# A change to a kernel

A Trainium2 kernel in raw Bass. Each change is traced through the code before it is run; then its result is given, and at the end why.

## The inputs

The reference program's inputs, by name, type and shape:

~~~text
dense_ctx: float32 [2048, 16]
ids: int32 [2048, 32]
tbl_0: float32 [12500, 64]
tbl_1: float32 [1000, 64]
tbl_2: float32 [12500, 64]
tbl_3: float32 [1250, 64]
tbl_4: float32 [1250, 64]
tbl_5: float32 [12500, 64]
tbl_6: float32 [12500, 64]
tbl_7: float32 [12500, 64]
tbl_8: float32 [1250, 64]
tbl_9: float32 [1000, 64]
tbl_10: float32 [12500, 64]
tbl_11: float32 [12500, 64]
tbl_12: float32 [1000, 64]
tbl_13: float32 [1250, 64]
tbl_14: float32 [125000, 64]
tbl_15: float32 [12500, 64]
tbl_16: float32 [12500, 64]
tbl_17: float32 [1250, 64]
tbl_18: float32 [12500, 64]
tbl_19: float32 [1250, 64]
tbl_20: float32 [1000, 64]
tbl_21: float32 [125000, 64]
tbl_22: float32 [1000, 64]
tbl_23: float32 [12500, 64]
tbl_24: float32 [1250, 64]
tbl_25: float32 [1000, 64]
tbl_26: float32 [12500, 64]
tbl_27: float32 [1000, 64]
tbl_28: float32 [1250, 64]
tbl_29: float32 [12500, 64]
tbl_30: float32 [12500, 64]
tbl_31: float32 [12500, 64]
W_top1: float32 [272, 512]
b_top1: float32 [512]
W_top2: float32 [512, 256]
b_top2: float32 [256]
W_top3: float32 [256, 1]
L0_rec_kernel: float32 [64, 496, 64]
L0_rec_W: float32 [256, 496]
L0_rec_b: float32 [256]
~~~

## The kernel

This version passes the check below.

~~~python
from contextlib import ExitStack
import concourse.bass as bass
from concourse import mybir
NUM_FIELDS = 32
EMB = 64
BATCH = 2048
DENSE = 16
D1 = 256
H1 = 512
H2 = 256
P = 128
COLS = 512
DOUBLES = NUM_FIELDS // 2
CHUNK_TILES = (1, 3, 4, 4, 4)
CHUNKS = [(sum(CHUNK_TILES[:i]), tiles) for i, tiles in enumerate(CHUNK_TILES)]
NCHUNKS = len(CHUNKS)
assert sum(CHUNK_TILES) * P == BATCH
SLOTS = []
for _m in range(1, DOUBLES):
    SLOTS += [(_m, _j) for _j in range(_m)]
    if _m % 4 == 3:
        SLOTS += [(_m - 2, None), (_m, None)]
NSLOTS = len(SLOTS)
FIRST_SLOT = {m: SLOTS.index((m, 0)) for m in range(1, DOUBLES)}
SLOT_BLOCK = []
BLOCKS = []
for _m, _j in SLOTS:
    SLOT_BLOCK.append(len(BLOCKS))
    BLOCKS += [(_m, None, 0)] if _j is None else [(_m, _j, 0), (_m, _j, 1)]
NBLOCKS = len(BLOCKS)
NQUADS = NBLOCKS // 4
assert NBLOCKS == 248
GROUP_QUADS = 32
HALVES = 2
QUARTER = 32
NGROUPS = -(-NQUADS // GROUP_QUADS)
PHASE = 2
NPHASES = NSLOTS // PHASE
TURN_EVERY = 2
RING = 3
SUM_LAG = 2
PROD_BLOCKS = 16
PROD_QUADS = PROD_BLOCKS // 4
TURNS_AHEAD = 4
SPARE_AT = NQUADS - (NGROUPS - 1) * GROUP_QUADS
SPARE = 32 - SPARE_AT
assert HALVES * 4 * SPARE == DENSE
NSUMS = NGROUPS * HALVES
LAYER_TERMS = [NSUMS] * 4 + [4] * 2 + [2]
NOUTS = len(LAYER_TERMS)
H1_OUTS, H2_OUTS = 4, 6
FIRST_LAYER_PHASE = 4
K_PIECES = [(1, 3), (4, 5), (6, 7), (8, 9), (10, 11), (12, 13), (14, 14), (15, 15)]
def row_slots(m):
    return [s for s, (row, j) in enumerate(SLOTS) if row == m and j is not None]
def piece_range(piece):
    first, last = K_PIECES[piece]
    start = FIRST_SLOT[first]
    end = FIRST_SLOT[last + 1] if last + 1 < DOUBLES else NSLOTS
    return start, end
def piece_of(s):
    return next(n for n in range(len(K_PIECES)) if piece_range(n)[0] <= s < piece_range(n)[1])
def last_slot_of_double(j):
    return max(s for s, (m, p) in enumerate(SLOTS) if j in (m, p) or (p is None and j == m - 1))
LAST_SLOT = [last_slot_of_double(j) for j in range(DOUBLES)]
def pair_index(r, c):
    return r * NUM_FIELDS - r * (r + 1) // 2 + c - r - 1
def block_pairs(n):
    m, j, half = BLOCKS[n]
    if j is None:
        return (2 * m, 2 * m + 1), (2 * m - 2, 2 * m - 1)
    return (2 * j, 2 * m + half), (2 * j + 1, 2 * m + half)
def sum_rows():
    rows = [0] * (NSUMS * P)
    for n in range(NBLOCKS):
        quad = n // 4
        for half, pair in enumerate(block_pairs(n)):
            rows[(quad // GROUP_QUADS * HALVES + half) * P + n % 4 * 32 + quad % GROUP_QUADS] = pair_index(*pair)
    return rows
def quads_done(phase):
    if phase < 0:
        return 0
    if phase >= NPHASES - 1:
        return NQUADS
    return SLOT_BLOCK[(phase + 1) * PHASE] // 4
def program():
    steps = [("fold", 0, 0)]
    steps += [("turn", 0, j) for j in range(TURNS_AHEAD)]
    for i in range(NCHUNKS):
        for phase in range(NPHASES):
            steps += [("slot", i, s) for s in range(phase * PHASE, (phase + 1) * PHASE)]
            if i == 0:
                turned = [j for j in range(TURNS_AHEAD, DOUBLES) if FIRST_SLOT[j] // PHASE - 1 == phase]
            else:
                turn = TURNS_AHEAD + phase // TURN_EVERY
                turned = [turn] if phase % TURN_EVERY == TURN_EVERY - 1 and turn < DOUBLES else []
            steps += [("turn", i, j) for j in turned]
            turn = (phase - NPHASES) // TURN_EVERY + TURNS_AHEAD
            if i + 1 < NCHUNKS and phase % TURN_EVERY == TURN_EVERY - 1 and turn >= 0:
                steps.append(("turn", i + 1, turn))
            if phase < SUM_LAG and i > 0:
                late = range(quads_done(NPHASES - 1 + phase - SUM_LAG), quads_done(NPHASES + phase - SUM_LAG))
                steps += [("sum", i - 1, q) for q in late]
            done = range(quads_done(phase - SUM_LAG - 1), quads_done(phase - SUM_LAG))
            steps += [("sum", i, q) for q in done]
            k = (phase - FIRST_LAYER_PHASE) // TURN_EVERY
            if i > 0 and phase % TURN_EVERY == TURN_EVERY - 1 and 0 <= k < NOUTS:
                steps.append(("layer", i - 1, k))
    steps += [("sum", NCHUNKS - 1, q) for q in range(quads_done(NPHASES - 1 - SUM_LAG), NQUADS)]
    steps += [("layer", NCHUNKS - 1, k) for k in range(NOUTS)]
    return steps
PROGRAM = program()
RING_USES = [step for step in PROGRAM if step[0] in ("slot", "turn", "layer")]
RING_USE = {step: n for n, step in enumerate(RING_USES)}
TURN_USE = {step[1:]: n for n, step in enumerate(step for step in PROGRAM if step[0] == "turn")}
def ring_bank(kind, i, which):
    return 2 * (RING_USE[kind, i, which] % RING)
def wait(engine, semaphore, count):
    if count > 0:
        engine.wait_ge(semaphore, count)
def build(nc, tables, ids, dense_t, k_slots, w_cols, l0_b, w_top1, b_top1, w_top2, b_top2, w_top3, out):
    fp32 = mybir.dt.float32
    i32 = mybir.dt.int32
    u32 = mybir.dt.uint32
    ALU = mybir.AluOpType
    ACT = mybir.ActivationFunctionType
    with ExitStack() as ctx:
        def sb(name, shape, dt=fp32):
            return ctx.enter_context(nc.sbuf_tensor(name, shape, dt))
        def psum(name, shape):
            return ctx.enter_context(nc.psum_tensor(name, shape, fp32))
        def sem(name):
            return ctx.enter_context(nc.semaphore(name))
        k_sb = sb("k_sb", [P, NSLOTS, P])
        emb = sb("emb", [P, DOUBLES, 4, 2, EMB])
        emb_t = sb("emb_t", [P, DOUBLES, COLS])
        prod = sb("prod", [P, PROD_BLOCKS, COLS])
        ids_sb = sb("ids_sb", [P, BATCH // P, NUM_FIELDS], i32)
        ident = sb("ident", [P, P])
        row_sel = sb("row_sel", [P, 63])
        w_comb_sb = sb("w_comb_sb", [P, NSUMS, H1])
        b_comb_sb = sb("b_comb_sb", [P, H1 // P])
        w2_sb = sb("w2_sb", [P, H1 // P, H2])
        w3_sb = sb("w3_sb", [P, H2 // P])
        l0_b_sb = sb("l0_b_sb", [P, D1 // P])
        b1_sb = sb("b1_sb", [P, H1 // P])
        b2_sb = sb("b2_sb", [P, H2 // P])
        sums_sb = sb("sums_sb", [P, NSUMS, COLS])
        h1_sb = sb("h1_sb", [P, H1 // P, COLS])
        h2_sb = sb("h2_sb", [P, H2 // P, COLS])
        y_sb = sb("y_sb", [1, BATCH])
        w_cols_sb, w1_sb = h1_sb[:, 0:D1 // P, :], h1_sb[:, D1 // P:, :]
        bilinear = psum("bilinear", [P, 2 * RING, COLS])
        sums = psum("sums", [P, HALVES, COLS])
        s_ids = [sem(f"s_ids{n}") for n in range(2)]
        s_k = [sem(f"s_k{n}") for n in range(len(K_PIECES))]
        s_factors = sem("s_factors")
        s_weights = sem("s_weights")
        s_consts = sem("s_consts")
        s_ident = sem("s_ident")
        s_folded = sem("s_folded")
        s_folded_out = sem("s_folded_out")
        s_gathered = [sem(f"s_gathered{j}") for j in range(DOUBLES)]
        s_turned = sem("s_turned")
        s_emb_t = sem("s_emb_t")
        s_bilinear = sem("s_bilinear")
        s_prod = sem("s_prod")
        s_summed = sem("s_summed")
        s_sums_out = sem("s_sums_out")
        s_dense = sem("s_dense")
        s_layer = sem("s_layer")
        s_layer_out = sem("s_layer_out")
        s_stored = sem("s_stored")
        def cols(i):
            return CHUNKS[i][1] * P
        def gathered_count(i):
            return 32 * (CHUNKS[i][0] + CHUNKS[i][1])
        block = ctx.enter_context(nc.Block())
        @block.sync
        def _(sp):
            ids_by_tile = ids.rearrange("(t p) f -> p t f", p=P)
            first = CHUNK_TILES[0]
            sp.dma_start(ids_sb[:, 0:first, :], ids_by_tile[:, 0:first, :]).then_inc(s_ids[0], 16)
            for piece in range(len(K_PIECES)):
                start, end = piece_range(piece)
                sp.dma_start(k_sb[:, start:end, :], k_slots[:, start:end, :]).then_inc(s_k[piece], 16)
                if piece == 0:
                    sp.dma_start(ids_sb[:, first:, :], ids_by_tile[:, first:, :]).then_inc(s_ids[1], 16)
            for i in range(NCHUNKS):
                at = CHUNKS[i][0] * P
                sp.wait_ge(s_sums_out, (i + 1) * NSUMS)
                for b in range(8):
                    row = 32 * (b % 4) + SPARE_AT
                    sp.dma_start(sums_sb[row:row + SPARE, NSUMS - HALVES + b // 4, 0:cols(i)],
                                 dense_t[b * SPARE:(b + 1) * SPARE, at:at + cols(i)]).then_inc(s_dense, 16)
            sp.wait_ge(s_layer_out, NCHUNKS * NOUTS)
            sp.dma_start(out, y_sb[:]).then_inc(s_stored, 16)
            sp.wait_ge(s_stored, 16)
        @block.gpsimd
        def _(pool):
            pool.wait_ge(s_ids[0], 16)
            for i, (start, tiles) in enumerate(CHUNKS):
                if i == 1:
                    pool.wait_ge(s_consts, 1)
                    pool.wait_ge(s_ids[1], 16)
                for j in range(DOUBLES):
                    if i > 0:
                        pool.wait_ge(s_turned, TURN_USE[i - 1, j] + 1)
                    for f in (2 * j, 2 * j + 1):
                        for t in range(tiles):
                            nc.gpsimd.indirect_dma_start(
                                emb[:, j, t, f % 2, :], None, tables[f],
                                bass.IndirectOffsetOnAxis(ap=ids_sb[:, start + t, f:f + 1].bitcast(u32), axis=0),
                            ).then_inc(s_gathered[j], 16)
                    if i == 0 and j == 0:
                        pool.wait_ge(s_consts, 1)
                        nc.gpsimd.affine_select(out=ident[:], in_=ident[:], compare_op=ALU.not_equal, fill=1.0,
                                                base=0, pattern=[[-1, P]], channel_multiplier=1).then_inc(s_ident, 1)
        @block.scalar
        def _(act):
            factors = (
                (w_cols_sb, w_cols.rearrange("(k p) n -> p k n", p=P)),
                (w1_sb, w_top1[0:D1, :].rearrange("(k p) n -> p k n", p=P)),
                (l0_b_sb[:], l0_b),
                (b1_sb[:], b_top1),
            )
            for dst, src in factors:
                act.dma_start(dst, src).then_inc(s_factors, 16)
            weights = [
                (w2_sb[:], w_top2.rearrange("(g p) n -> p g n", p=P)),
                (w3_sb[:], w_top3),
                (b2_sb[:], b_top2),
            ]
            for b in range(8):
                row = 32 * (b % 4) + SPARE_AT
                weights.append((w_comb_sb[row:row + SPARE, NSUMS - HALVES + b // 4, :],
                                w_top1[D1 + b * SPARE:D1 + (b + 1) * SPARE, :]))
            for dst, src in weights:
                act.dma_start(dst, src).then_inc(s_weights, 16)
            def turn_out(i, j):
                act.wait_ge(s_turned, TURN_USE[i, j] + 1)
                if i > 0:
                    act.wait_ge(s_prod, (i - 1) * NSLOTS + LAST_SLOT[j] + 1)
                nc.scalar.activation(emb_t[:, j, 0:cols(i)], bilinear[:, ring_bank("turn", i, j), 0:cols(i)],
                                     ACT.Copy).then_inc(s_emb_t, 1)
            def group_out(i, g):
                act.wait_ge(s_summed, i * NQUADS + min(GROUP_QUADS * (g + 1), NQUADS))
                wait(act, s_layer, (i - 1) * NOUTS + H1_OUTS)
                for half in range(HALVES):
                    nc.scalar.activation(sums_sb[:, g * HALVES + half, 0:cols(i)], sums[:, half, 0:cols(i)],
                                         ACT.Copy).then_inc(s_sums_out, 1)
            def layer_out(i, k):
                n = cols(i)
                source = bilinear[:, ring_bank("layer", i, k), 0:n]
                act.wait_ge(s_layer, i * NOUTS + k + 1)
                if k < H1_OUTS:
                    nc.scalar.activation(h1_sb[:, k, 0:n], source, ACT.Relu,
                                         bias=b_comb_sb[:, k:k + 1]).then_inc(s_layer_out, 1)
                elif k < H2_OUTS:
                    m = k - H1_OUTS
                    nc.scalar.activation(h2_sb[:, m, 0:n], source, ACT.Relu,
                                         bias=b2_sb[:, m:m + 1]).then_inc(s_layer_out, 1)
                else:
                    at = CHUNKS[i][0] * P
                    nc.scalar.activation(y_sb[:, at:at + n], source[0:1, :], ACT.Copy).then_inc(s_layer_out, 1)
            for kind, i, which in PROGRAM:
                if kind == "turn":
                    turn_out(i, which)
                elif kind == "sum" and ((which + 1) % GROUP_QUADS == 0 or which == NQUADS - 1):
                    group_out(i, which // GROUP_QUADS)
                elif kind == "layer":
                    layer_out(i, which)
        @block.vector
        def _(dve):
            nc.vector.memset(ident[:], 0.0).then_inc(s_consts, 1)
            nc.vector.memset(row_sel[:], 0.0).then_inc(s_consts, 1)
            dve.wait_ge(s_consts, 2)
            nc.vector.memset(row_sel[:, 31:32], 1.0).then_inc(s_consts, 1)
            dve.wait_ge(s_factors, 16 * 4)
            dve.wait_ge(s_folded, 1)
            nc.vector.tensor_tensor(b_comb_sb[:], bilinear[:, NSUMS, 0:H1 // P], b1_sb[:], ALU.add).then_inc(s_folded_out, 1)
            for at, g in enumerate(reversed(range(NSUMS))):
                dve.wait_ge(s_folded, at + 2)
                if g >= NSUMS - HALVES:
                    parts_out = [slice(32 * b, 32 * b + SPARE_AT) for b in range(4)]
                else:
                    parts_out = [slice(0, P)]
                for rows in parts_out:
                    last = nc.vector.tensor_copy(w_comb_sb[rows, g, :], bilinear[rows, g, :])
                last.then_inc(s_folded_out, 1)
            def multiply(i, s):
                m, j = SLOTS[s]
                n = cols(i)
                g = i * NSLOTS + s
                bank = ring_bank("slot", i, s)
                quad = i * NQUADS + SLOT_BLOCK[s] // 4
                at = (i * NBLOCKS + SLOT_BLOCK[s]) % PROD_BLOCKS
                wait(dve, s_summed, quad - PROD_QUADS + 1)
                dve.wait_ge(s_bilinear, g + 1)
                if j is None:
                    nc.vector.tensor_tensor(prod[EMB:P, at, 0:n], bilinear[EMB:P, bank, 0:n],
                                            emb_t[EMB:P, m - 1, 0:n], ALU.mult)
                    last = nc.vector.tensor_tensor(prod[0:EMB, at, 0:n], bilinear[0:EMB, bank + 1, 0:n],
                                                   emb_t[0:EMB, m, 0:n], ALU.mult)
                else:
                    last = nc.vector.tensor_tensor(prod[:, at:at + 2, 0:n], bilinear[:, bank:bank + 2, 0:n],
                                                   emb_t[:, j:j + 1, 0:n].to_broadcast([P, 2, n]), ALU.mult)
                last.then_inc(s_prod, 1)
            for kind, i, which in PROGRAM:
                if kind == "slot":
                    multiply(i, which)
        @block.tensor
        def _(pe):
            def fold():
                pe.wait_ge(s_factors, 16 * 4)
                for m in range(H1 // P):
                    for k in range(D1 // P):
                        last = nc.tensor.matmul(bilinear[:, NSUMS, m:m + 1], w1_sb[:, k, m * P:(m + 1) * P],
                                                l0_b_sb[:, k:k + 1], start=k == 0, stop=k == D1 // P - 1)
                last.then_inc(s_folded, 1)
                for g in reversed(range(NSUMS)):
                    for k in range(D1 // P):
                        last = nc.tensor.matmul(bilinear[:, g, :], w_cols_sb[:, k, g * P:(g + 1) * P], w1_sb[:, k, :],
                                                start=k == 0, stop=k == D1 // P - 1)
                    last.then_inc(s_folded, 1)
                pe.wait_ge(s_consts, 3)
                pe.wait_ge(s_ident, 1)
                pe.wait_ge(s_folded_out, 1 + NSUMS)
            def ring_free(kind, i, which):
                use = RING_USE[kind, i, which] - RING
                if use < 0:
                    return
                kind, i, which = RING_USES[use]
                if kind == "slot":
                    pe.wait_ge(s_prod, i * NSLOTS + which + 1)
                elif kind == "turn":
                    pe.wait_ge(s_emb_t, TURN_USE[i, which] + 1)
                else:
                    pe.wait_ge(s_layer_out, i * NOUTS + which + 1)
            def turn(i, j):
                ring_free("turn", i, j)
                pe.wait_ge(s_gathered[j], gathered_count(i))
                for t in range(CHUNKS[i][1]):
                    last = nc.tensor.transpose(bilinear[:, ring_bank("turn", i, j), t * P:(t + 1) * P],
                                               emb[:, j, t, :, :], ident[:])
                last.then_inc(s_turned, 1)
            def slot(i, s):
                m, j = SLOTS[s]
                n = cols(i)
                bank = ring_bank("slot", i, s)
                if i == 0 and (s == 0 or piece_of(s) != piece_of(s - 1)):
                    pe.wait_ge(s_k[piece_of(s)], 16)
                if j == 0:
                    pe.wait_ge(s_emb_t, TURN_USE[i, m] + 1)
                ring_free("slot", i, s)
                low = m if j is not None else m - 1
                for row, double in ((0, low), (EMB, m)):
                    for col in range(0, P, QUARTER):
                        last = nc.tensor.matmul(bilinear[col:col + QUARTER, bank + row // EMB, 0:n],
                                                k_sb[row:row + EMB, s, col:col + QUARTER],
                                                emb_t[row:row + EMB, double, 0:n], start=True, stop=True,
                                                tile_position=(row, col))
                last.then_inc(s_bilinear, 1)
            def slot_of_block(n):
                return max(s for s in range(NSLOTS) if SLOT_BLOCK[s] <= n)
            def sum_quad(i, quad):
                n = cols(i)
                group, pos = divmod(quad, GROUP_QUADS)
                if pos == 0:
                    wait(pe, s_sums_out, i * NSUMS + group * HALVES)
                pe.wait_ge(s_prod, i * NSLOTS + slot_of_block(4 * quad + 3) + 1)
                at = (i * NBLOCKS + 4 * quad) % PROD_BLOCKS
                for half in range(HALVES):
                    rows = slice(half * EMB, (half + 1) * EMB)
                    for b in range(4):
                        last = nc.tensor.matmul(sums[32 * b:32 * b + 32, half, 0:n], row_sel[rows, 31 - pos:63 - pos],
                                                prod[rows, at + b, 0:n], start=pos == 0,
                                                stop=pos == GROUP_QUADS - 1 or quad == NQUADS - 1,
                                                tile_position=(half * EMB, 32 * b))
                last.then_inc(s_summed, 1)
            def layer(i, k):
                n = cols(i)
                if i == 0 and k == 0:
                    pe.wait_ge(s_weights, 16 * 11)
                ring_free("layer", i, k)
                if k < H1_OUTS:
                    pe.wait_ge(s_sums_out, (i + 1) * NSUMS)
                elif k < H2_OUTS:
                    pe.wait_ge(s_layer_out, i * NOUTS + H1_OUTS)
                else:
                    pe.wait_ge(s_layer_out, i * NOUTS + H2_OUTS)
                for term in range(LAYER_TERMS[k]):
                    if k < H1_OUTS:
                        if term == NSUMS - HALVES:
                            pe.wait_ge(s_dense, (i + 1) * (16 * 8))
                        weights, x = w_comb_sb[:, term, k * P:(k + 1) * P], sums_sb[:, term, 0:n]
                    elif k < H2_OUTS:
                        weights, x = w2_sb[:, term, (k - H1_OUTS) * P:(k - H1_OUTS + 1) * P], h1_sb[:, term, 0:n]
                    else:
                        weights, x = w3_sb[:, term:term + 1], h2_sb[:, term, 0:n]
                    last = nc.tensor.matmul(bilinear[0:weights.shape[1], ring_bank("layer", i, k), 0:n], weights, x,
                                            start=term == 0, stop=term == LAYER_TERMS[k] - 1)
                last.then_inc(s_layer, 1)
            for kind, i, which in PROGRAM:
                if kind == "fold":
                    fold()
                elif kind == "turn":
                    turn(i, which)
                elif kind == "slot":
                    slot(i, which)
                elif kind == "sum":
                    sum_quad(i, which)
                elif kind == "layer":
                    layer(i, which)
def kernel(**inputs):
    import numpy as np
    import concourse.bacc as bacc
    from concourse.bass_utils import run_bass_kernel_spmd
    nc = bacc.Bacc("TRN2", target_bir_lowering=False, num_devices=1)
    arrays = {}
    def give(name, a):
        a = np.ascontiguousarray(a)
        arrays[name] = a
        return nc.dram_tensor(name, a.shape, mybir.dt.from_np(a.dtype), kind="ExternalInput").ap()
    def columns(v):
        return np.asarray(v).reshape(-1, P).T
    tables = [give(f"table_{f}", inputs[f"tbl_{f}"]) for f in range(NUM_FIELDS)]
    ids = give("ids", inputs["ids"])
    dense_t = give("dense_t", np.asarray(inputs["dense_ctx"]).T)
    k = np.asarray(inputs["L0_rec_kernel"])
    operands = np.zeros((2, EMB, NSLOTS, 2, EMB), k.dtype)
    for s, (m, j) in enumerate(SLOTS):
        if j is None:
            operands[0, :, s, 1] = k[:, pair_index(2 * m - 2, 2 * m - 1), :].T
            operands[1, :, s, 0] = k[:, pair_index(2 * m, 2 * m + 1), :]
        else:
            for half in range(2):
                for r in range(2):
                    operands[half, :, s, r] = k[:, pair_index(2 * j + r, 2 * m + half), :]
    k_slots = give("k_slots", operands.reshape(P, NSLOTS, P))
    w_cols = give("w_cols", np.asarray(inputs["L0_rec_W"])[:, sum_rows()])
    l0_b = give("l0_b", columns(inputs["L0_rec_b"]))
    w_top1 = give("w_top1", inputs["W_top1"])
    b_top1 = give("b_top1", columns(inputs["b_top1"]))
    w_top2 = give("w_top2", inputs["W_top2"])
    b_top2 = give("b_top2", columns(inputs["b_top2"]))
    w_top3 = give("w_top3", columns(inputs["W_top3"]))
    out = nc.dram_tensor("out", (1, BATCH), mybir.dt.float32, kind="ExternalOutput").ap()
    build(nc, tables, ids, dense_t, k_slots, w_cols, l0_b, w_top1, b_top1, w_top2, b_top2, w_top3, out)
    r = run_bass_kernel_spmd(nc, [arrays], core_ids=[0])
    return np.asarray(r.results[0]["out"]).reshape(BATCH, 1)
~~~

## The check

Each version is built for the chip and then run in the instruction-level simulator with its race detector on. The run must end, and the outputs must be finite and agree with the reference within bounds. A version can fail by a data race, a semaphore race, a deadlock, NaN or inf, wrong values, a read of memory that it has not written, or a refusal by the build. The simulator fills memory that was never written with NaN and refuses most reads of bytes that still belong to an earlier tile. The race detector takes semaphore waits and drains, with what follows from them, as order. Queue order serves between TensorE's matmuls and transposes, except in the row-tile case below; on another engine it does not order a compute instruction's write after an earlier compute instruction's read, whatever the distance. It also counts as data races, when nothing orders them, two engines on one PSUM bank and 32-partition quadrant, reads included; two matmuls from different row tiles of one tiling mode into one bank and quadrant; and two Pool instructions in which different Q7 cores both read or both write the same 16 partitions, the cores being counted from each operand's start partition. A wait on an engine's compute instruction covers its earlier compute instructions. Most reads of SBUF or PSUM bytes last written under another tensor's name are refused, padding included.

## Change 1, to the kernel above

~~~diff
--- before.py
+++ after.py
@@ -15,13 +15,19 @@
 CHUNKS = [(sum(CHUNK_TILES[:i]), tiles) for i, tiles in enumerate(CHUNK_TILES)]
 NCHUNKS = len(CHUNKS)
 assert sum(CHUNK_TILES) * P == BATCH
-SLOTS = []
+BATCHED_FIELDS = 8
+BATCHED_DOUBLES = BATCHED_FIELDS // 2
+FIRST_BATCHED = 8
+BATCHED = BATCHED_FIELDS * 2 * (DOUBLES - FIRST_BATCHED)
+OPERANDS = []
 for _m in range(1, DOUBLES):
-    SLOTS += [(_m, _j) for _j in range(_m)]
+    OPERANDS += [(_m, _j) for _j in range(_m)]
     if _m % 4 == 3:
-        SLOTS += [(_m - 2, None), (_m, None)]
+        OPERANDS += [(_m - 2, None), (_m, None)]
+NOPERANDS = len(OPERANDS)
+FIRST_OPERAND = {m: OPERANDS.index((m, 0)) for m in range(1, DOUBLES)}
+SLOTS = [(m, j) for m, j in OPERANDS if m < FIRST_BATCHED or j is None or j >= BATCHED_DOUBLES]
 NSLOTS = len(SLOTS)
-FIRST_SLOT = {m: SLOTS.index((m, 0)) for m in range(1, DOUBLES)}
 SLOT_BLOCK = []
 BLOCKS = []
 for _m, _j in SLOTS:
@@ -29,37 +35,39 @@
     BLOCKS += [(_m, None, 0)] if _j is None else [(_m, _j, 0), (_m, _j, 1)]
 NBLOCKS = len(BLOCKS)
 NQUADS = NBLOCKS // 4
-assert NBLOCKS == 248
+assert NBLOCKS % 4 == 0 and 2 * NBLOCKS + BATCHED == 496
 GROUP_QUADS = 32
 HALVES = 2
 QUARTER = 32
 NGROUPS = -(-NQUADS // GROUP_QUADS)
-PHASE = 2
-NPHASES = NSLOTS // PHASE
-TURN_EVERY = 2
 RING = 3
-SUM_LAG = 2
-PROD_BLOCKS = 16
+SUM_LAG = 4
+PROD_BLOCKS = 12
 PROD_QUADS = PROD_BLOCKS // 4
+BATCH_PRODS = 3
 TURNS_AHEAD = 4
-SPARE_AT = NQUADS - (NGROUPS - 1) * GROUP_QUADS
+TURN_EVERY = 4
+FIRST_LAYER = 8
+LAYER_EVERY = 4
+FIRST_BATCH_AFTER = 20
+REDUCE_LAG = 2
+BATCHED_AT = NQUADS - (NGROUPS - 1) * GROUP_QUADS
+BATCHED_ROWS = BATCHED // (HALVES * 4)
+SPARE_AT = BATCHED_AT + BATCHED_ROWS
 SPARE = 32 - SPARE_AT
-assert HALVES * 4 * SPARE == DENSE
+assert HALVES * 4 * SPARE == DENSE and BATCHED_ROWS % BATCHED_FIELDS == 0
 NSUMS = NGROUPS * HALVES
 LAYER_TERMS = [NSUMS] * 4 + [4] * 2 + [2]
 NOUTS = len(LAYER_TERMS)
 H1_OUTS, H2_OUTS = 4, 6
-FIRST_LAYER_PHASE = 4
 K_PIECES = [(1, 3), (4, 5), (6, 7), (8, 9), (10, 11), (12, 13), (14, 14), (15, 15)]
-def row_slots(m):
-    return [s for s, (row, j) in enumerate(SLOTS) if row == m and j is not None]
 def piece_range(piece):
     first, last = K_PIECES[piece]
-    start = FIRST_SLOT[first]
-    end = FIRST_SLOT[last + 1] if last + 1 < DOUBLES else NSLOTS
+    start = FIRST_OPERAND[first]
+    end = FIRST_OPERAND[last + 1] if last + 1 < DOUBLES else NOPERANDS
     return start, end
-def piece_of(s):
-    return next(n for n in range(len(K_PIECES)) if piece_range(n)[0] <= s < piece_range(n)[1])
+def piece_of_row(m):
+    return next(n for n, (first, last) in enumerate(K_PIECES) if first <= m <= last)
 def last_slot_of_double(j):
     return max(s for s, (m, p) in enumerate(SLOTS) if j in (m, p) or (p is None and j == m - 1))
 LAST_SLOT = [last_slot_of_double(j) for j in range(DOUBLES)]
@@ -70,49 +78,80 @@
     if j is None:
         return (2 * m, 2 * m + 1), (2 * m - 2, 2 * m - 1)
     return (2 * j, 2 * m + half), (2 * j + 1, 2 * m + half)
+def batched_row(m, c):
+    half, n = divmod(((m - FIRST_BATCHED) * 2 + c) * BATCHED_FIELDS, 4 * BATCHED_ROWS)
+    return half, n // BATCHED_ROWS * 32 + BATCHED_AT + n % BATCHED_ROWS
 def sum_rows():
     rows = [0] * (NSUMS * P)
     for n in range(NBLOCKS):
         quad = n // 4
         for half, pair in enumerate(block_pairs(n)):
             rows[(quad // GROUP_QUADS * HALVES + half) * P + n % 4 * 32 + quad % GROUP_QUADS] = pair_index(*pair)
+    for m in range(FIRST_BATCHED, DOUBLES):
+        for c in range(2):
+            half, row = batched_row(m, c)
+            for r in range(BATCHED_FIELDS):
+                rows[(NSUMS - HALVES + half) * P + row + r] = pair_index(r, 2 * m + c)
     return rows
-def quads_done(phase):
-    if phase < 0:
-        return 0
-    if phase >= NPHASES - 1:
-        return NQUADS
-    return SLOT_BLOCK[(phase + 1) * PHASE] // 4
+def units(i):
+    tiles = CHUNKS[i][1]
+    batches = [(m, t) for m in range(FIRST_BATCHED, DOUBLES) for t in range(tiles)]
+    after = SLOTS.index((FIRST_BATCHED, BATCHED_DOUBLES)) if i == 0 else FIRST_BATCH_AFTER
+    order, done = [], 0
+    for s in range(NSLOTS):
+        order.append(("slot", i, s))
+        while done < len(batches) and after + done * (NSLOTS - after) / len(batches) <= s:
+            order.append(("batch", i, batches[done]))
+            done += 1
+    order += [("batch", i, b) for b in batches[done:]]
+    return order
+def row_of(unit):
+    kind, i, which = unit
+    return SLOTS[which][0] if kind == "slot" else which[0]
+UNITS = [units(i) for i in range(NCHUNKS)]
+ALL_UNITS = [unit for order in UNITS for unit in order]
+FIRST_OF_ROW = [{m: next(u for u in order if row_of(u) == m) for m in range(1, DOUBLES)} for order in UNITS]
+def last_slot_of_quad(quad):
+    return max(s for s in range(NSLOTS) if SLOT_BLOCK[s] <= 4 * quad + 3)
 def program():
     steps = [("fold", 0, 0)]
     steps += [("turn", 0, j) for j in range(TURNS_AHEAD)]
-    for i in range(NCHUNKS):
-        for phase in range(NPHASES):
-            steps += [("slot", i, s) for s in range(phase * PHASE, (phase + 1) * PHASE)]
-            if i == 0:
-                turned = [j for j in range(TURNS_AHEAD, DOUBLES) if FIRST_SLOT[j] // PHASE - 1 == phase]
-            else:
-                turn = TURNS_AHEAD + phase // TURN_EVERY
-                turned = [turn] if phase % TURN_EVERY == TURN_EVERY - 1 and turn < DOUBLES else []
-            steps += [("turn", i, j) for j in turned]
-            turn = (phase - NPHASES) // TURN_EVERY + TURNS_AHEAD
-            if i + 1 < NCHUNKS and phase % TURN_EVERY == TURN_EVERY - 1 and turn >= 0:
+    sums, reduces = [], []
+    for at, (kind, i, which) in enumerate(ALL_UNITS):
+        steps.append((kind, i, which))
+        if kind == "slot":
+            quads = [q for q in range(NQUADS) if last_slot_of_quad(q) == which]
+            sums += [(at + SUM_LAG, ("sum", i, q)) for q in quads]
+            if which == NSLOTS - 1:
+                sums.append((at + SUM_LAG + 6, ("join", i, 0)))
+            if i > 0 and which % TURN_EVERY == TURN_EVERY - 1 and TURNS_AHEAD + which // TURN_EVERY < DOUBLES:
+                steps.append(("turn", i, TURNS_AHEAD + which // TURN_EVERY))
+            turn = (which - NSLOTS) // TURN_EVERY + TURNS_AHEAD
+            if i + 1 < NCHUNKS and which % TURN_EVERY == TURN_EVERY - 1 and turn >= 0:
                 steps.append(("turn", i + 1, turn))
-            if phase < SUM_LAG and i > 0:
-                late = range(quads_done(NPHASES - 1 + phase - SUM_LAG), quads_done(NPHASES + phase - SUM_LAG))
-                steps += [("sum", i - 1, q) for q in late]
-            done = range(quads_done(phase - SUM_LAG - 1), quads_done(phase - SUM_LAG))
-            steps += [("sum", i, q) for q in done]
-            k = (phase - FIRST_LAYER_PHASE) // TURN_EVERY
-            if i > 0 and phase % TURN_EVERY == TURN_EVERY - 1 and 0 <= k < NOUTS:
+            k = (which - FIRST_LAYER) // LAYER_EVERY
+            if i > 0 and which % LAYER_EVERY == LAYER_EVERY - 1 and 0 <= k < NOUTS:
                 steps.append(("layer", i - 1, k))
-    steps += [("sum", NCHUNKS - 1, q) for q in range(quads_done(NPHASES - 1 - SUM_LAG), NQUADS)]
+        else:
+            reduces += [(at + REDUCE_LAG * (half + 1), ("reduce", i, (*which, half))) for half in range(HALVES)]
+        if i == 0:
+            ahead = ALL_UNITS[at + 1:at + 4]
+            steps += [("turn", 0, row_of(u)) for u in ahead[-1:] if u[1] == 0 and row_of(u) >= TURNS_AHEAD
+                      and FIRST_OF_ROW[0][row_of(u)] == u]
+        while reduces and reduces[0][0] <= at:
+            steps.append(reduces.pop(0)[1])
+        while sums and sums[0][0] <= at:
+            steps.append(sums.pop(0)[1])
+    steps += [step for at, step in reduces] + [step for at, step in sums]
     steps += [("layer", NCHUNKS - 1, k) for k in range(NOUTS)]
     return steps
 PROGRAM = program()
-RING_USES = [step for step in PROGRAM if step[0] in ("slot", "turn", "layer")]
+RING_USES = [step for step in PROGRAM if step[0] in ("slot", "batch", "turn", "layer")]
 RING_USE = {step: n for n, step in enumerate(RING_USES)}
 TURN_USE = {step[1:]: n for n, step in enumerate(step for step in PROGRAM if step[0] == "turn")}
+BATCH_USE = {step[1:]: n for n, step in enumerate(step for step in PROGRAM if step[0] == "batch")}
+REDUCE_USE = {step[1:]: n for n, step in enumerate(step for step in PROGRAM if step[0] == "reduce")}
+BATCHES_TO = [sum(1 for i, b in BATCH_USE if i < chunk) for chunk in range(NCHUNKS + 1)]
 def ring_bank(kind, i, which):
     return 2 * (RING_USE[kind, i, which] % RING)
 def wait(engine, semaphore, count):
@@ -131,10 +170,13 @@
             return ctx.enter_context(nc.psum_tensor(name, shape, fp32))
         def sem(name):
             return ctx.enter_context(nc.semaphore(name))
-        k_sb = sb("k_sb", [P, NSLOTS, P])
-        emb = sb("emb", [P, DOUBLES, 4, 2, EMB])
+        k_sb = sb("k_sb", [P, NOPERANDS, P])
+        emb_first = sb("emb_first", [P, 2, 4, BATCHED_FIELDS, EMB])
+        emb = sb("emb", [P, DOUBLES - BATCHED_DOUBLES, 4, 2, EMB])
         emb_t = sb("emb_t", [P, DOUBLES, COLS])
         prod = sb("prod", [P, PROD_BLOCKS, COLS])
+        batch_prod = sb("batch_prod", [P, BATCH_PRODS, 2, COLS])
+        batch_sums = sb("batch_sums", [P, 4, HALVES, P])
         ids_sb = sb("ids_sb", [P, BATCH // P, NUM_FIELDS], i32)
         ident = sb("ident", [P, P])
         row_sel = sb("row_sel", [P, 63])
@@ -147,8 +189,8 @@
         b2_sb = sb("b2_sb", [P, H2 // P])
         sums_sb = sb("sums_sb", [P, NSUMS, COLS])
         h1_sb = sb("h1_sb", [P, H1 // P, COLS])
-        h2_sb = sb("h2_sb", [P, H2 // P, COLS])
-        y_sb = sb("y_sb", [1, BATCH])
+        h2_sb = sums_sb[:, 0:H2 // P, :]
+        y_sb = h1_sb[0:1, 0, :]
         w_cols_sb, w1_sb = h1_sb[:, 0:D1 // P, :], h1_sb[:, D1 // P:, :]
         bilinear = psum("bilinear", [P, 2 * RING, COLS])
         sums = psum("sums", [P, HALVES, COLS])
@@ -165,6 +207,10 @@
         s_emb_t = sem("s_emb_t")
         s_bilinear = sem("s_bilinear")
         s_prod = sem("s_prod")
+        s_batch = sem("s_batch")
+        s_batch_prod = sem("s_batch_prod")
+        s_reduced = sem("s_reduced")
+        s_joined = sem("s_joined")
         s_summed = sem("s_summed")
         s_sums_out = sem("s_sums_out")
         s_dense = sem("s_dense")
@@ -175,6 +221,10 @@
             return CHUNKS[i][1] * P
         def gathered_count(i):
             return 32 * (CHUNKS[i][0] + CHUNKS[i][1])
+        def fields_of(i, j, t):
+            if j < BATCHED_DOUBLES:
+                return emb_first[:, i % 2, t, 2 * j:2 * j + 2, :]
+            return emb[:, j - BATCHED_DOUBLES, t, :, :]
         block = ctx.enter_context(nc.Block())
         @block.sync
         def _(sp):
@@ -193,9 +243,9 @@
                     row = 32 * (b % 4) + SPARE_AT
                     sp.dma_start(sums_sb[row:row + SPARE, NSUMS - HALVES + b // 4, 0:cols(i)],
                                  dense_t[b * SPARE:(b + 1) * SPARE, at:at + cols(i)]).then_inc(s_dense, 16)
-            sp.wait_ge(s_layer_out, NCHUNKS * NOUTS)
-            sp.dma_start(out, y_sb[:]).then_inc(s_stored, 16)
-            sp.wait_ge(s_stored, 16)
+                sp.wait_ge(s_layer_out, (i + 1) * NOUTS)
+                sp.dma_start(out[:, at:at + cols(i)], y_sb[:, 0:cols(i)]).then_inc(s_stored, 16)
+            sp.wait_ge(s_stored, NCHUNKS * 16)
         @block.gpsimd
         def _(pool):
             pool.wait_ge(s_ids[0], 16)
@@ -204,12 +254,15 @@
                     pool.wait_ge(s_consts, 1)
                     pool.wait_ge(s_ids[1], 16)
                 for j in range(DOUBLES):
-                    if i > 0:
+                    if j >= BATCHED_DOUBLES and i > 0:
                         pool.wait_ge(s_turned, TURN_USE[i - 1, j] + 1)
+                    elif i > 1:
+                        pool.wait_ge(s_turned, TURN_USE[i - 2, j] + 1)
+                        pool.wait_ge(s_batch_prod, BATCHES_TO[i - 1])
                     for f in (2 * j, 2 * j + 1):
                         for t in range(tiles):
                             nc.gpsimd.indirect_dma_start(
-                                emb[:, j, t, f % 2, :], None, tables[f],
+                                fields_of(i, j, t)[:, f % 2, :], None, tables[f],
                                 bass.IndirectOffsetOnAxis(ap=ids_sb[:, start + t, f:f + 1].bitcast(u32), axis=0),
                             ).then_inc(s_gathered[j], 16)
                     if i == 0 and j == 0:
@@ -241,11 +294,16 @@
                 act.wait_ge(s_turned, TURN_USE[i, j] + 1)
                 if i > 0:
                     act.wait_ge(s_prod, (i - 1) * NSLOTS + LAST_SLOT[j] + 1)
+                    if j >= FIRST_BATCHED:
+                        act.wait_ge(s_batch_prod, BATCH_USE[i - 1, (j, CHUNKS[i - 1][1] - 1)] + 1)
                 nc.scalar.activation(emb_t[:, j, 0:cols(i)], bilinear[:, ring_bank("turn", i, j), 0:cols(i)],
                                      ACT.Copy).then_inc(s_emb_t, 1)
             def group_out(i, g):
-                act.wait_ge(s_summed, i * NQUADS + min(GROUP_QUADS * (g + 1), NQUADS))
-                wait(act, s_layer, (i - 1) * NOUTS + H1_OUTS)
+                if g < NGROUPS - 1:
+                    act.wait_ge(s_summed, i * NQUADS + GROUP_QUADS * (g + 1))
+                else:
+                    act.wait_ge(s_joined, i + 1)
+                wait(act, s_layer, i * NOUTS)
                 for half in range(HALVES):
                     nc.scalar.activation(sums_sb[:, g * HALVES + half, 0:cols(i)], sums[:, half, 0:cols(i)],
                                          ACT.Copy).then_inc(s_sums_out, 1)
@@ -253,6 +311,8 @@
                 n = cols(i)
                 source = bilinear[:, ring_bank("layer", i, k), 0:n]
                 act.wait_ge(s_layer, i * NOUTS + k + 1)
+                if k == 0:
+                    wait(act, s_stored, i * 16)
                 if k < H1_OUTS:
                     nc.scalar.activation(h1_sb[:, k, 0:n], source, ACT.Relu,
                                          bias=b_comb_sb[:, k:k + 1]).then_inc(s_layer_out, 1)
@@ -261,13 +321,28 @@
                     nc.scalar.activation(h2_sb[:, m, 0:n], source, ACT.Relu,
                                          bias=b2_sb[:, m:m + 1]).then_inc(s_layer_out, 1)
                 else:
-                    at = CHUNKS[i][0] * P
-                    nc.scalar.activation(y_sb[:, at:at + n], source[0:1, :], ACT.Copy).then_inc(s_layer_out, 1)
+                    nc.scalar.activation(y_sb[:, 0:n], source[0:1, :], ACT.Copy).then_inc(s_layer_out, 1)
+            def reduce(i, m, t, c):
+                use = BATCH_USE[i, (m, t)]
+                act.wait_ge(s_batch_prod, use + 1)
+                if REDUCE_USE[i, (m, t, c)] == 2 * BATCHES_TO[i]:
+                    wait(act, s_joined, i)
+                half, row = batched_row(m, c)
+                for f in range(BATCHED_FIELDS):
+                    products = batch_prod[:, use % BATCH_PRODS, c, f * EMB:(f + 1) * EMB]
+                    last = nc.scalar.activation(products, products, ACT.Copy,
+                                                accum_out=batch_sums[:, t, half, row + f:row + f + 1])
+                last.then_inc(s_reduced, 1)
+            act.wait_ge(s_consts, 4)
             for kind, i, which in PROGRAM:
                 if kind == "turn":
                     turn_out(i, which)
-                elif kind == "sum" and ((which + 1) % GROUP_QUADS == 0 or which == NQUADS - 1):
+                elif kind == "sum" and (which + 1) % GROUP_QUADS == 0:
                     group_out(i, which // GROUP_QUADS)
+                elif kind == "join":
+                    group_out(i, NGROUPS - 1)
+                elif kind == "reduce":
+                    reduce(i, *which)
                 elif kind == "layer":
                     layer_out(i, which)
         @block.vector
@@ -276,6 +351,7 @@
             nc.vector.memset(row_sel[:], 0.0).then_inc(s_consts, 1)
             dve.wait_ge(s_consts, 2)
             nc.vector.memset(row_sel[:, 31:32], 1.0).then_inc(s_consts, 1)
+            nc.vector.memset(batch_sums[:], 0.0).then_inc(s_consts, 1)
             dve.wait_ge(s_factors, 16 * 4)
             dve.wait_ge(s_folded, 1)
             nc.vector.tensor_tensor(b_comb_sb[:], bilinear[:, NSUMS, 0:H1 // P], b1_sb[:], ALU.add).then_inc(s_folded_out, 1)
@@ -306,9 +382,19 @@
                     last = nc.vector.tensor_tensor(prod[:, at:at + 2, 0:n], bilinear[:, bank:bank + 2, 0:n],
                                                    emb_t[:, j:j + 1, 0:n].to_broadcast([P, 2, n]), ALU.mult)
                 last.then_inc(s_prod, 1)
+            def multiply_batch(i, m, t):
+                use = BATCH_USE[i, (m, t)]
+                bank = ring_bank("batch", i, (m, t))
+                wait(dve, s_reduced, 2 * (use - BATCH_PRODS + 1))
+                dve.wait_ge(s_batch, use + 1)
+                first = emb_first[:, i % 2, t, :, :].rearrange("p f e -> p (f e)").unsqueeze(1)
+                nc.vector.tensor_tensor(batch_prod[:, use % BATCH_PRODS, :, :], bilinear[:, bank:bank + 2, :],
+                                        first.to_broadcast([P, 2, COLS]), ALU.mult).then_inc(s_batch_prod, 1)
             for kind, i, which in PROGRAM:
                 if kind == "slot":
                     multiply(i, which)
+                elif kind == "batch":
+                    multiply_batch(i, *which)
         @block.tensor
         def _(pe):
             def fold():
@@ -323,7 +409,7 @@
                         last = nc.tensor.matmul(bilinear[:, g, :], w_cols_sb[:, k, g * P:(g + 1) * P], w1_sb[:, k, :],
                                                 start=k == 0, stop=k == D1 // P - 1)
                     last.then_inc(s_folded, 1)
-                pe.wait_ge(s_consts, 3)
+                pe.wait_ge(s_consts, 4)
                 pe.wait_ge(s_ident, 1)
                 pe.wait_ge(s_folded_out, 1 + NSUMS)
             def ring_free(kind, i, which):
@@ -333,6 +419,8 @@
                 kind, i, which = RING_USES[use]
                 if kind == "slot":
                     pe.wait_ge(s_prod, i * NSLOTS + which + 1)
+                elif kind == "batch":
+                    pe.wait_ge(s_batch_prod, BATCH_USE[i, which] + 1)
                 elif kind == "turn":
                     pe.wait_ge(s_emb_t, TURN_USE[i, which] + 1)
                 else:
@@ -342,40 +430,61 @@
                 pe.wait_ge(s_gathered[j], gathered_count(i))
                 for t in range(CHUNKS[i][1]):
                     last = nc.tensor.transpose(bilinear[:, ring_bank("turn", i, j), t * P:(t + 1) * P],
-                                               emb[:, j, t, :, :], ident[:])
+                                               fields_of(i, j, t), ident[:])
                 last.then_inc(s_turned, 1)
+            def row_ready(unit):
+                m, i = row_of(unit), unit[1]
+                if FIRST_OF_ROW[i][m] == unit:
+                    if i == 0:
+                        pe.wait_ge(s_k[piece_of_row(m)], 16)
+                    pe.wait_ge(s_emb_t, TURN_USE[i, m] + 1)
             def slot(i, s):
                 m, j = SLOTS[s]
                 n = cols(i)
                 bank = ring_bank("slot", i, s)
-                if i == 0 and (s == 0 or piece_of(s) != piece_of(s - 1)):
-                    pe.wait_ge(s_k[piece_of(s)], 16)
-                if j == 0:
-                    pe.wait_ge(s_emb_t, TURN_USE[i, m] + 1)
+                operand = OPERANDS.index((m, j))
+                row_ready(("slot", i, s))
                 ring_free("slot", i, s)
                 low = m if j is not None else m - 1
                 for row, double in ((0, low), (EMB, m)):
                     for col in range(0, P, QUARTER):
                         last = nc.tensor.matmul(bilinear[col:col + QUARTER, bank + row // EMB, 0:n],
-                                                k_sb[row:row + EMB, s, col:col + QUARTER],
+                                                k_sb[row:row + EMB, operand, col:col + QUARTER],
                                                 emb_t[row:row + EMB, double, 0:n], start=True, stop=True,
                                                 tile_position=(row, col))
                 last.then_inc(s_bilinear, 1)
-            def slot_of_block(n):
-                return max(s for s in range(NSLOTS) if SLOT_BLOCK[s] <= n)
+            def batch(i, m, t):
+                bank = ring_bank("batch", i, (m, t))
+                operand = FIRST_OPERAND[m]
+                row_ready(("batch", i, (m, t)))
+                ring_free("batch", i, (m, t))
+                for row in (0, EMB):
+                    for col in range(0, P, QUARTER):
+                        last = nc.tensor.matmul(bilinear[col:col + QUARTER, bank + row // EMB, :],
+                                                emb_t[row:row + EMB, m, t * P + col:t * P + col + QUARTER],
+                                                k_sb[row:row + EMB, operand:operand + BATCHED_DOUBLES, :],
+                                                start=True, stop=True, tile_position=(row, col))
+                last.then_inc(s_batch, 1)
+            def join(i):
+                pe.wait_ge(s_reduced, 2 * BATCHES_TO[i + 1])
+                for half in range(HALVES):
+                    for t in range(CHUNKS[i][1]):
+                        last = nc.tensor.matmul(sums[:, half, t * P:(t + 1) * P], batch_sums[:, t, half, :], ident[:],
+                                                start=False, stop=True)
+                last.then_inc(s_joined, 1)
             def sum_quad(i, quad):
                 n = cols(i)
                 group, pos = divmod(quad, GROUP_QUADS)
                 if pos == 0:
                     wait(pe, s_sums_out, i * NSUMS + group * HALVES)
-                pe.wait_ge(s_prod, i * NSLOTS + slot_of_block(4 * quad + 3) + 1)
+                pe.wait_ge(s_prod, i * NSLOTS + last_slot_of_quad(quad) + 1)
                 at = (i * NBLOCKS + 4 * quad) % PROD_BLOCKS
                 for half in range(HALVES):
                     rows = slice(half * EMB, (half + 1) * EMB)
                     for b in range(4):
                         last = nc.tensor.matmul(sums[32 * b:32 * b + 32, half, 0:n], row_sel[rows, 31 - pos:63 - pos],
                                                 prod[rows, at + b, 0:n], start=pos == 0,
-                                                stop=pos == GROUP_QUADS - 1 or quad == NQUADS - 1,
+                                                stop=pos == GROUP_QUADS - 1,
                                                 tile_position=(half * EMB, 32 * b))
                 last.then_inc(s_summed, 1)
             def layer(i, k):
@@ -408,8 +517,12 @@
                     turn(i, which)
                 elif kind == "slot":
                     slot(i, which)
+                elif kind == "batch":
+                    batch(i, *which)
                 elif kind == "sum":
                     sum_quad(i, which)
+                elif kind == "join":
+                    join(i)
                 elif kind == "layer":
                     layer(i, which)
 def kernel(**inputs):
@@ -428,8 +541,8 @@
     ids = give("ids", inputs["ids"])
     dense_t = give("dense_t", np.asarray(inputs["dense_ctx"]).T)
     k = np.asarray(inputs["L0_rec_kernel"])
-    operands = np.zeros((2, EMB, NSLOTS, 2, EMB), k.dtype)
-    for s, (m, j) in enumerate(SLOTS):
+    operands = np.zeros((2, EMB, NOPERANDS, 2, EMB), k.dtype)
+    for s, (m, j) in enumerate(OPERANDS):
         if j is None:
             operands[0, :, s, 1] = k[:, pair_index(2 * m - 2, 2 * m - 1), :].T
             operands[1, :, s, 0] = k[:, pair_index(2 * m, 2 * m + 1), :]
@@ -437,7 +550,7 @@
             for half in range(2):
                 for r in range(2):
                     operands[half, :, s, r] = k[:, pair_index(2 * j + r, 2 * m + half), :]
-    k_slots = give("k_slots", operands.reshape(P, NSLOTS, P))
+    k_slots = give("k_slots", operands.reshape(P, NOPERANDS, P))
     w_cols = give("w_cols", np.asarray(inputs["L0_rec_W"])[:, sum_rows()])
     l0_b = give("l0_b", columns(inputs["L0_rec_b"]))
     w_top1 = give("w_top1", inputs["W_top1"])
~~~

### Trace

1. The hunks in order.
 - Constants: OPERANDS now holds the old 128-entry list, and SLOTS drops the entries with m >= 8 and j < 4. PROD_BLOCKS goes 16 to 12, SUM_LAG becomes 4 units, and BATCHED_AT, BATCHED_ROWS and SPARE_AT are set.
 - `sum_rows`, `units`, `program`: new "batch", "reduce" and "join" steps.
 - Buffers: `emb_first` (two parities), a smaller `emb`, `batch_prod`, `batch_sums`. `h2_sb` now lies in `sums_sb` and `y_sb` in `h1_sb`.
 - Semaphores: s_batch, s_batch_prod, s_reduced, s_joined.
 - Sync: one store per chunk. Pool: new gather waits. Scalar: reduce, group_out, layer_out. Vector: a fourth memset and multiply_batch. Tensor: batch, join, row_ready. Host: operands indexed by OPERANDS.

2. Counts. OPERANDS has 120 + 8 = 128 entries and SLOTS 128 - 32 = 96. NBLOCKS = 88*2 + 8 = 184, and 2*184 + 128 = 496, so the assert holds. NQUADS = 46, NGROUPS = 2, NSUMS = 4, BATCHED_AT = 14, BATCHED_ROWS = 16, SPARE_AT = 30, SPARE = 2. The fold banks 0..4 are as before. 184 % 12 = 4 and the j=None slots come in twos, so each pair starts at an even block and `at:at + 2` never wraps. Closed.

3. Does SBUF fit? Bytes per partition: 65536 (k_sb) + 16384 + 24576 + 32768 + 24576 + 12288 + 4096 + 2048 + 512 + 252 + 8192 + 16 + 4096 + 8 + 8 + 16 + 8 + 8192 + 8192 = 211764. The Trainium skill's SBUF page gives about 208 KiB usable. It fits by about 1,000.

4. Batch operands. Stationary `emb_t[row:row + EMB, m, t * P + col:...]` is 64 x 32. Moving `k_sb[row:row + EMB, operand:operand + BATCHED_DOUBLES, :]` is 64 x 512. The two row tiles write banks `bank` and `bank + 1`, never one bank. Columns run over (j, r, e), which matches `emb_first` flattened as (f, e). multiply_batch has one PSUM input and one SBUF input. Legal.

5. Reduce and join. multiply_batch waits for s_reduced >= 2*(use - 2), which covers both halves of batch use - 3 before its buffer is rewritten. The first reduce of a chunk waits for s_joined >= i. Join uses `start=False` after group 1's pos 0 matmuls have set the bits in all four quadrants of both banks, so it adds; rows outside the batched ones hold zero from the memset. Values close.

6. Aliases. `y_sb` is written after s_layer reaches i*7 + 7, hence after layers 4 and 5 have read h1. The next h1[0] write waits `wait(act, s_stored, i * 16)`. h2 overwrites sums_sb terms 0 and 1 only after s_layer for k = 4, when layers 0..3 have been read. The next group_out waits for s_layer >= i*7. Closed.

7. Gathers. For j < 4 and i = 1 neither branch waits: the first needs j >= 4, the second i > 1. The bytes are safe, being the other parity. Do the counts also hold? PE waits `pe.wait_ge(s_gathered[j], gathered_count(i))` = 32 for chunk 0, while chunk 1's six DMAs add to the same semaphore. Pool passes only s_ids[0], s_consts and s_ids[1] before them, and nothing from PE. The skill's DMA page warns that two DMAs in flight on one semaphore can fill each other's count. So increments of chunk 1 are not ordered with chunk 0's wait: a semaphore race by construction. It stays open as a fault.

8. The program across a chunk boundary. Let slot 95 of chunk 0 be unit A. Chunk 0's batches follow slots 32, 40, ..., 88, so slot 95 is its last unit, and slot s of chunk 1 is unit A + 1 + s. At A the list `sums` receives (A+4, quad 45) and then (A+10, join). Slot 1 of chunk 1, unit A+2, closes quad 0 and appends (A+6, ("sum", 1, 0)) behind the join. The loop `while sums and sums[0][0] <= at` looks only at the head, so sum(1, 0) waits behind the join until unit A+10, which is slot 9. The slot is appended before the pops, giving PE order: slot 6, slot 7, turn(1, 5), slot 8, slot 9, join, sum(1, 0).

9. Can the vector engine get that far with 12 product blocks? Slots 0..5 fill blocks 0..11. Slot 6 is (1, None), with SLOT_BLOCK 12. `quad = i * NQUADS + SLOT_BLOCK[s] // 4` = 46 + 3 = 49, and `wait(dve, s_summed, quad - PROD_QUADS + 1)` waits for 47. All of chunk 0 supplies 46. The 47th increment is sum(1, 0). So the multiply of slot 6 cannot start before sum(1, 0) finishes on PE.

10. Does PE reach sum(1, 0) without that multiply? Ring uses near there: slot 6, slot 7, turn(1, 5) (from which = 7, since 7 % 4 == 3), slot 8. With RING = 3, `ring_free("slot", 1, 8)` resolves to slot 6 and runs `pe.wait_ge(s_prod, i * NSLOTS + which + 1)` = 96 + 7 = 103. s_prod stands at 102 after slot 5. PE stops at slot 8, ahead of slot 9, join and sum(1, 0). Vector stops at slot 6. Each waits for the other.

11. Is there an escape? s_summed has only sum_quad as a source and s_prod only multiply. Both engines follow PROGRAM in order, and no later PE step is issued before slot 8. With 16 blocks, PROD_QUADS = 4, so slot 6 would need only 46; the smaller ring of products is what closes the cycle. In the middle of a chunk the lag works: quad q's sum comes ahead of the first slot that needs it, without a join at the head of the list. The stop is specific to the boundary and certain.

12. Remaining places. Later chunks turn row 8 after slot 19, and the first batch comes after slot 20. Chunk 0 turns each row from 4 up three units ahead. Join precedes layer(0, 0), placed after slot 11. In turn_out, s_batch_prod guards emb_t rows 8 and up. These close.

13. Weighing. Two faults stand. The cycle between PE slot(1, 8) and the vector engine's slot(1, 6) occurs on every schedule, on the first crossing into chunk 1. The shared s_gathered count is also unordered and could be reported earlier if the detector judges it while running; PE is likely past its chunk 0 wait by the time those gathers issue. The certain stop ranks first: the forecast is a hang, with a semaphore race as the alternative.

Verdict before the run: it deadlocks (chance of passing: 3 in 100).

### Result

The version failed with a semaphore race.

~~~text
SemaphoreRace: PE (I-6331) waits for semaphore $116 s_gathered0 >= 32, which can be met by Pool (I-123) (incremented it to 16), Pool (I-126) (incremented it to 32) and also by Pool (I-225) (incremented it to 48), Pool (I-228) (incremented it to 64): on hardware the wait may pass after either.
~~~

## Trying a fix

Step 7 found this: $116 is s_gathered0, its wait for 32 is PE's in turn(0, 0), I-123 and I-126 are chunk 0's gathers, I-225 and I-228 chunk 1's. Pool must wait for the previous chunk's turn. Steps 8 to 11's cycle needs an earlier join.

~~~diff
--- before.py
+++ after.py
@@ -124,5 +124,5 @@
             sums += [(at + SUM_LAG, ("sum", i, q)) for q in quads]
             if which == NSLOTS - 1:
-                sums.append((at + SUM_LAG + 6, ("join", i, 0)))
+                sums.append((at + SUM_LAG + 2, ("join", i, 0)))
             if i > 0 and which % TURN_EVERY == TURN_EVERY - 1 and TURNS_AHEAD + which // TURN_EVERY < DOUBLES:
                 steps.append(("turn", i, TURNS_AHEAD + which // TURN_EVERY))
@@ -255,8 +255,7 @@
                     pool.wait_ge(s_ids[1], 16)
                 for j in range(DOUBLES):
-                    if j >= BATCHED_DOUBLES and i > 0:
+                    if i > 0:
                         pool.wait_ge(s_turned, TURN_USE[i - 1, j] + 1)
-                    elif i > 1:
-                        pool.wait_ge(s_turned, TURN_USE[i - 2, j] + 1)
+                    if j < BATCHED_DOUBLES and i > 1:
                         pool.wait_ge(s_batch_prod, BATCHES_TO[i - 1])
                     for f in (2 * j, 2 * j + 1):
~~~

The s_turned wait puts chunk i's increments behind PE's wait for chunk i - 1, for every double. Both parities stay. The join falls due at A+6, after the last reduces at A+3, and sum(1, 0) follows it there, ahead of slot 6's wait for 47. All waits then point backwards in PROGRAM. What remains is a data race or a wrong value in the batch path that the early stop hid; a pass is likelier. Chance of passing: 82 in 100.

The patched version stopped with an error in the simulator.

~~~text
RuntimeError: I-9488: start=False matmul into sums outside an open accumulation group in that PSUM bank (none started, already stopped, or the data belongs to another group): missing start=True?
~~~

### A second try, on top of the first

The first try's faults are gone: no semaphore race is reported and no deadlock shows; another fault, hidden until now, appears. I-9488 is a `start=False` matmul into `sums` with no open group. About 3150 instructions after I-6331 in turn(0, 0), that is likely join(1): chunk 0 issues some 1400, chunk 1 some 1600. Change 1's join sets `stop=True` on every `t`. Chunk 0 has one tile, so each bank is stopped once, by its last matmul. Chunk 1 has three: `t = 0` closes the bank's group, opened by quad 32's `start=pos == 0`, and `t = 1` then adds to a closed one. The group must stay open until the last tile of each half, so only that one may stop it. Fold, layer and sum_quad already stop only on their last term.

~~~diff
--- before.py
+++ after.py
@@ -470,5 +470,5 @@
                     for t in range(CHUNKS[i][1]):
                         last = nc.tensor.matmul(sums[:, half, t * P:(t + 1) * P], batch_sums[:, t, half, :], ident[:],
-                                                start=False, stop=True)
+                                                start=False, stop=t == CHUNKS[i][1] - 1)
                 last.then_inc(s_joined, 1)
             def sum_quad(i, quad):
~~~

Each half is its own bank, so its group now runs from quad 32 through every tile of the join and closes at the last. Chunk 0 still stops at its only tile. No wait, count or buffer moves. The risks are a checker that wants a stop on every column range before ScalarE reads, and a fault in chunks 2 to 4, where both parities are first reused; the waits recounted there close. Chance of passing: 85 in 100.

The patched version passed the check.

The run confirms the three edits together. The first two were not tested apart; the `stop` line is all that differs between the last two runs, and nothing was run on a chip. The first try's A+3 is the due point of the last reduces in a four-tile chunk; in chunk 0 they fall due at A-3, so the join still comes after them. The `s_turned` wait cures the race and the earlier join the cycle. The `stop` edit satisfies the check's group rule, but the Trainium skill's PSUM page gives `last_mm` no observable effect, so trn2 would add the same values before it. Given up: gathers running ahead of the previous chunk's turn, and four units of join lag.

## Why change 1 failed

Two rules decide the runs. A wait for a count of DMA increments is safe only if every increment it did not count is ordered after the wait, or after the increments that it counted. In the original, `pool.wait_ge(s_turned, TURN_USE[i - 1, j] + 1)` stood before the gathers of every chunk after the first, and a turn completes only after its own wait. For j < 4 the change dropped that order while the chunks still shared a semaphore. The Trainium skill's DMA page agrees: sixteen engines finish independently, so two DMAs in flight on one semaphore can pass a wait early. A chip could transpose bytes not yet landed; not run.

The second rule is the simulator's, for matmuls issued as this kernel's are: a `start=False` matmul needs a group still open in its PSUM bank, and `stop=True` closes it for every column of the bank in the quadrants written, not only for the columns written. Other quadrants stay open: with pos 31, `sum_quad` stops at `b = 0` and still adds at `b = 1`. The original closed each group in `sum_quad` with its last quad; the change moved group 1's close into the join's loop over tiles.

The trace in hindsight. Step 7 found the race, but step 13 put it second: "PE is likely past its chunk 0 wait by the time those gathers issue". That argues from likely timing, while the race is decided by order, and step 7 had already shown that Pool waits on nothing from PE before those gathers. It also lies earlier: `turn(0, 0)` is among PE's first waits, whereas the cycle starts only at slot 6 of chunk 1. Comparing turn(0, 0) with slot(1, 6) in `PROGRAM` would have ranked the race first.

The cycle of steps 8 to 11 recounts correctly, but no run met it. The patched version does not have it: with `at + SUM_LAG + 2` the join and sum(1, 0) both come after slot 5, before slot 6.

Step 5 checked the join's `start=False` and the written bits, and closed. It did not ask where the group ends. Reading `stop=True` inside `for t in range(CHUNKS[i][1])` with chunk 1's three tiles would have shown a group closed at `t = 0` and used again; chunk 0's single tile hides it.

To carry over. When double-buffering drops a wait that held back the next round's DMAs, check not only that their bytes are apart: if the rounds share a completion semaphore, the later increments must still be ordered after the earlier round's wait or after the increments that it counts. When a structural race and a certain deadlock both stand, compare where in the program each is first met. When a loop adds to an open accumulation group with matmuls issued as this kernel's are, the simulator needs that no pass closes it in quadrants of the bank to which a later pass still adds; count with more than one pass.
